# A change to a kernel

A Trainium2 kernel in raw Bass. Each change is traced through the code before it is run; then its result is given, and at the end why.

## The inputs

From the reference program:

~~~python
kernel_name = 'mk_seq_postln_d4_jaxref_r8_c8ce41'
~~~

The reference program's inputs, by name, type and shape:

~~~text
L0_attn_x: float32 [4, 512, 128]
L0_attn_QK: float32 [128, 128]
L0_attn_VO: float32 [128, 128]
L0_ffn_w1_w: float32 [512, 128]
L0_ffn_w1_s: float32 [512]
L0_ffn_w2_w: float32 [512, 128]
L0_ffn_w2_s: float32 [512]
L0_ffn_h1_w: float32 [512, 512]
L0_ffn_h1_s: float32 [512]
L0_ffn_h2_w: float32 [512, 512]
L0_ffn_h2_s: float32 [512]
L0_ffn_w3_w: float32 [128, 512]
L0_ffn_w3_s: float32 [128]
L1_attn_Wq: float32 [1024, 128]
L1_attn_Wk: float32 [256, 128]
L1_attn_Wv: float32 [256, 128]
L1_attn_Wo: float32 [128, 1024]
L1_ffn_fast_b: float32 [16, 16]
L1_ffn_w_fc: float32 [512, 128]
L1_ffn_w_proj: float32 [128, 512]
L1_ffn_u: float32 [512, 16]
L1_ffn_v: float32 [16, 128]
L1_ffn_gate: float32 []
L2_attn_W_attn: float32 [3072, 128]
L2_attn_b_attn: float32 [3072]
L2_attn_W_proj: float32 [128, 1024]
L2_attn_b_proj: float32 [128]
L2_ffn_Wg: float32 [128, 8]
L2_ffn_bg: float32 [8]
L2_ffn_W1: float32 [8, 128, 512]
L2_ffn_W2: float32 [8, 512, 128]
L2_ffn_W3: float32 [8, 128, 512]
L3_attn_Wq: float32 [128, 1024]
L3_attn_bq: float32 [1024]
L3_attn_Wk: float32 [128, 1024]
L3_attn_bk: float32 [1024]
L3_attn_Wv: float32 [128, 1024]
L3_attn_bv: float32 [1024]
L3_attn_Wo: float32 [1024, 128]
L3_attn_bo: float32 [128]
L3_ffn_router_W: float32 [128, 8]
L3_ffn_router_b: float32 [8]
L3_ffn_W1: float32 [8, 128, 512]
L3_ffn_b1: float32 [8, 512]
L3_ffn_W2: float32 [8, 512, 128]
L3_ffn_b2: float32 [8, 128]
~~~

## The kernel

This version passes the check below. Parts that the changes do not touch are left out, as marked.

~~~python
from collections import namedtuple
from contextlib import ExitStack
import numpy as np
import concourse.bass as bass
from concourse import mybir
FP32 = mybir.dt.float32
ALU = mybir.AluOpType
ACT = mybir.ActivationFunctionType
AX = mybir.AxisListType
P = 128
BATCH, T = 4, 512
NT = T // P
HID = 512
NM = HID // P
HD = 64
NH = 16
NPAIR = NH // 2
NKV = 4
NE = 8
RANK = 16
EPS = 1e-5
NEG = -1.0e38
BIG = 3.0e38
KEEP = max(1, int(T * 0.2)) - 1
ROUND = 12582912.0
SLOT = 3 * HID
NSLOT = 3
KB = 4
OWN = 8
CHUNK = 3 * 512
Chunk = namedtuple("Chunk", "half first_query ragged pieces cols")
def score_chunks():
    def pack(half, first_query, ragged, keys, starts):
        at, out = 0, []
        for k in starts:
            w = HD // 2 - first_query - (k % (HD // 2) if ragged else 0)
            out.append((k, keys, w, at))
            at += keys * NH * w
        assert at <= CHUNK
        return Chunk(half, first_query, ragged, out, at)
# ... lines 41 to 44 left out
def transformer(nc, inp, out, last_stage=8):
    ctx = ExitStack()
    with ctx:
        def sb(name, cols, rows=P):
            return ctx.enter_context(nc.sbuf_tensor(name, [rows, cols], FP32))
        sems = []
        def sem(name):
            s = ctx.enter_context(nc.semaphore(name))
            sems.append(s)
            return s
# ... lines 55 to 95 left out
        AR, LENT = 24576, 2 * HID + 2 * NM * HID + NM * P
        arena = sb("arena", AR + LENT)
        top = [AR]
        def take(cols):
            a = arena[:, top[0]:top[0] + cols]
            top[0] += cols
            assert top[0] <= AR + LENT, top[0]
            return a
# ... lines 104 to 108 left out
        mx = take(NH * NT)
        nb = take(NH * NT)
        rsum = take(NH * NT)
        rinv = take(NH * NT)
        PRG = [take(2 * T) for _ in range(4)]
        PR = [PRG[j // 2][:, j % 2 * T:(j % 2 + 1) * T] for j in range(NT)]
        start = top[0]
        OT = take(T)
        QT = take(T)
        PT0 = take(NT * T)
        RB = take(T)
        RS = take(T)
        top[0] = start
        V = take(NT * NH * HD)
        QA = take(NPAIR * T)
        KA = take(NPAIR * T)
        PT = [take(2 * T) for _ in range(2)]
        BM = take(NT * T)
        SC = arena[:, 4 * NH * NT:4 * NH * NT + NT * T]
        KP = take(T)
        TK = take(16)
        assert top[0] <= AR
        top[0] = 0
        HA = take(NM * T)
        HB = take(NM * T)
        TMP = [take(T) for _ in range(2)]
        XS = [take(T) for _ in range(2)]
        HR = [take(T) for _ in range(3)]
        GT = take(T)
        L = take(NT * NE)
        L2 = take(NT * NE)
        F1 = take(NT * NE)
        F2 = take(NT * NE)
        EX = take(NT * NE)
        G = take(NT * NE)
        sm = take(8 * NT)
        top[0] = 0
        Q3 = [take(NH * HD) for _ in range(2)]
        K3 = [take(NH * HD) for _ in range(2)]
        PMX = take(NH * HD)
        PMN = take(NH * HD)
        KH = [take(NH * HD) for _ in range(2)]
        QN = take(NH * HD // 2)
        RD = QN
        AT = [take(NH * HD) for _ in range(2)]
        NB = take(NH * OWN)
        D3 = [take(CHUNK) for _ in range(5)]
        W3 = [take(CHUNK) for _ in range(2)]
        EA = take(HD * NH * OWN)
        top[0] = 0
        lat = take(HID)
        absw = take(HID)
        qw = take(HID)
        rows = take(16)
        uT = take(HID)
        vv = take(P)
        fbT = take(RANK)
        T1 = take(P)
        gate = take(1)
        psum = ctx.enter_context(nc.psum_tensor("psum", [P, 8, 512], FP32))
        psS = [psum[:, 0, :], psum[:, 1, :]]
        psT = psum[:, 2, :]
# ... lines 171 to 173 left out
        def tiles(a, n=P):
            return a.rearrange("p (a n) -> p a n", n=n)
# ... lines 176 to 193 left out
        with nc.Block() as block:
            @block.sync
            def _(sp):
                sp.dma_start(uT[0:RANK, :], inp["L1_ffn_u"]).then_inc(small_in, 16)
                sp.dma_start(vv[0:RANK, :], inp["L1_ffn_v"]).then_inc(small_in, 16)
                sp.dma_start(fbT[0:RANK, 0:RANK], inp["L1_ffn_fast_b"]).then_inc(small_in, 16)
                sp.dma_start(gate, inp["L1_ffn_gate"].partition_broadcast(P)).then_inc(small_in, 16)
                for m in range(NM + 1):
                    if m > 0:
                        sp.wait_ge(q_ready, m)
                    if m < NM:
                        sp.dma_start(lat[:, 0:P], inp["L1_ffn_w_fc"][m * P:(m + 1) * P, :]).then_inc(quant_in, 16)
                    else:
                        sp.dma_start(lat, inp["L1_ffn_w_proj"]).then_inc(quant_in, 16)
            @block.scalar
            def _(act):
                def load(dst, src):
                    act.dma_start(dst, src).then_inc(weights_in, 16)
                    n_w[0] += 16
                load(wqk0[:], inp["L0_attn_QK"])
# ... lines 214 to 244 left out
            @block.gpsimd
            def _(pool):
                nc.gpsimd.memset(ident[:], 0.0).then_inc(consts, 1)
                nc.gpsimd.memset(ustrict[:], 1.0).then_inc(consts, 1)
                nc.gpsimd.memset(ones[:], 1.0).then_inc(consts, 1)
                nc.gpsimd.memset(cmask[:], 0.0).then_inc(consts, 1)
                nc.gpsimd.memset(mhalf[:], -0.5).then_inc(consts, 1)
                for e in range(NE):
                    nc.gpsimd.memset(prio[:, e:e + 1], float(NE - e)).then_inc(consts, 1)
                for f in first:
                    nc.gpsimd.memset(f[:], 0.0).then_inc(consts, 1)
                pool.wait_ge(consts, 7 + NE)
                for f, far in zip(first, (-BIG, BIG)):
                    nc.gpsimd.memset(f[:].rearrange("p (h c) -> p h c", h=NH)[:, :, 0], far).then_inc(consts, 1)
                nc.gpsimd.affine_select(out=ident[:], in_=ident[:], compare_op=ALU.not_equal, fill=1.0,
                                        base=0, pattern=[[-1, P]], channel_multiplier=1).then_inc(consts, 1)
# ... lines 261 to 265 left out
            def _(dve):
                n = [0]
                def then(ins):
                    n[0] += 1
                    ins.then_inc(q_dve, 1)
                    dve.wait_ge(q_dve, n[0])
                for m in range(NM + 1):
# ... lines 273 to 287 left out
                    then(nc.vector.tensor_tensor(a, a, w, ALU.add))
                    nc.vector.tensor_scalar(q, a, rows[:, 1:2], None, ALU.mult).then_inc(q_ready, 1)
                dve.wait_ge(small_in, 64)
                dve.wait_ge(lr_pe, 1)
# ... lines 292 to 294 left out
                dve.wait_ge(q_pe, NM + 1)
                nc.vector.tensor_tensor(wfc[:], absw, psS[0], ALU.add).then_inc(q_out, 1)
                nc.vector.tensor_copy(wpj[:], psO).then_inc(q_out, 1)
                dve.wait_ge(fold_pe, 1)
                nc.vector.tensor_tensor(bo2[:], bp2[:], psN[:, 0:1], ALU.add).then_inc(q_out, 1)
            @block.tensor
            def _(pe):
# ... lines 302 to 324 left out
        def norm_sems(name):
            return {k: sem(f"{name}_{k}") for k in ("res", "resT", "stat", "aggr", "veps", "rstd", "x", "xps", "xT")}
        def attn_sems(name):
            return {k: sem(f"{name}_{k}") for k in (
                "q", "q_sb", "scores", "masked", "negmax", "probs", "xt", "pt", "pv", "rinv", "spread", "r", "r_sb", "OT",
                "proj")}
        def heads_sems(name):
            return {k: sem(f"{name}_{k}") for k in (
                "filled", "moved", "scores", "masked", "negmax", "probs", "rinv", "scaled", "xt", "pt", "pt_dve", "pv", "OT", "proj")}
        def ffn_sems(name):
            return {k: sem(f"{name}_{k}") for k in ("up", "act", "hid", "down")}
        def moe_sems(name):
            return {k: sem(f"{name}_{k}") for k in (
                "logits", "route", "exp", "gates", "gT", "gT_sb", "gb", "gb_sb", "up", "act", "hid", "downs")}
        w_in = [sem(f"w_in{j}") for j in range(NSLOT)]
        w0_in = sem("w0_in")
        def arrived(j):
            return w_in[j % NSLOT], 16 * sum(3 if i < NE else 2 for i in range(j % NSLOT, j + 1, NSLOT))
        nrm = norm_sems("norm")
        a0, a1, a2 = attn_sems("a0"), heads_sems("a1"), heads_sems("a2")
        f0, f1 = ffn_sems("f0"), ffn_sems("f1")
        m2, m3 = moe_sems("m2"), moe_sems("m3")
        pr_ = {k: sem(f"prune_{k}") for k in ("s0", "sc", "ff", "bias", "w", "step")}
        c3 = {k: sem(f"c3_{k}") for k in (
            "d", "e", "w", "den", "num", "attn", "proj", "qk", "qk_sb", "v", "kh", "prod", "chain", "rT",
            "own", "own_den", "own_w", "own_num", "q_ps", "neg")}
        def x_ready(eng, stage):
            if stage > 0:
                eng.wait_ge(nrm["xT"], stage)
        def norm_pe(pe, j):
            n = nrm
            pe.wait_ge(n["res"], j + 1)
            for i in range(NT):
                nc.tensor.transpose(psR[i], rT[:, i * P:(i + 1) * P], ident[:]).then_inc(n["resT"], 1)
            for i in range(NT):
                pe.wait_ge(n["x"], NT * j + i + 1)
                last = nc.tensor.transpose(psO[:, i * P:(i + 1) * P], x[:, i * P:(i + 1) * P], ident[:])
            last.then_inc(n["xps"], 1)
        def norm_act(act, j):
            n = nrm
            act.wait_ge(n["xps"], j + 1)
            nc.scalar.activation(xT[:], psO, ACT.Copy).then_inc(n["xT"], 1)
        def norm_dve(dve, j, f, done, value, scale=None, bias=None, twice=False):
            n = nrm
            if f is None:
                return norm_rows(dve, j)
            dve.wait_ge(done, value)
            op = ALU.mult if scale is not None else ALU.add
            by = scale if scale is not None else bias if bias is not None else 0.0
            if twice:
                nc.vector.scalar_tensor_tensor(rT[:], xT[:], 2.0, f, ALU.mult, ALU.add).then_inc(n["res"], 1)
            else:
                nc.vector.scalar_tensor_tensor(rT[:], f, by, xT[:], op, ALU.add).then_inc(n["res"], 1)
            norm_rows(dve, j)
        def norm_rows(dve, j):
# ... lines 380 to 386 left out
            dve.wait_ge(n["aggr"], NT * (j + 1))
            nc.vector.tensor_scalar(veps[:], tiles(mv[:], 2)[:, :, 1], EPS, None, ALU.add).then_inc(n["veps"], 1)
            dve.wait_ge(n["rstd"], j + 1)
            for i in range(NT):
                nc.vector.tensor_scalar(x[:, i * P:(i + 1) * P], psR[i], mv[:, 2 * i:2 * i + 1],
                                        rstd[:, i:i + 1], ALU.subtract, ALU.mult).then_inc(n["x"], 1)
        def norm_pool(pool, j):
            n = nrm
            pool.wait_ge(n["veps"], j + 1)
            nc.gpsimd.tensor_tensor(rstd[:], veps[:], mhalf[:], ALU.pow).then_inc(n["rstd"], 1)
        def attn_pe(pe):
            s = a0
# ... lines 399 to 422 left out
        def attn_act(act):
            s = a0
            act.wait_ge(s["q"], 1)
            nc.scalar.activation(QT, psN[:, 0:T], ACT.Copy).then_inc(s["q_sb"], 1)
            for u in range(NT):
                act.wait_ge(s["negmax"], u + 1)
                nc.scalar.activation(PR[u], psum[:, (0, 1, 6, 7)[u], :], ACT.Exp, bias=nb[:, u:u + 1],
                                     scale=float(P) ** -0.5, accum_out=rsum[:, u:u + 1]).then_inc(s["probs"], 1)
            for u in range(NT):
                act.wait_ge(s["xt"], u + 1)
                nc.scalar.activation(tiles(PT0, T)[:, :, u * P:(u + 1) * P], tiles(psum[:, (2, 5)[u % 2], :]), ACT.Copy)\
                    .then_inc(s["pt"], 1)
            act.wait_ge(s["r"], 1)
            nc.scalar.activation(RB, psN[:, 0:T], ACT.Copy).then_inc(s["r_sb"], 1)
        def attn_dve(dve):
            s = a0
            for u in range(NT):
                dve.wait_ge(s["scores"], u + 1)
                nc.vector.tensor_reduce(mx[:, u:u + 1], psum[:, (0, 1, 6, 7)[u], :], AX.X, ALU.max).then_inc(s["masked"], 1)
                dve.wait_ge(s["masked"], u + 1)
                nc.vector.tensor_scalar(nb[:, u:u + 1], mx[:, u:u + 1], -float(P) ** -0.5, None, ALU.mult)\
                    .then_inc(s["negmax"], 1)
            dve.wait_ge(s["probs"], NT)
            nc.vector.reciprocal(rinv[:, 0:NT], rsum[:, 0:NT]).then_inc(s["rinv"], 1)
            dve.wait_ge(s["pv"], 1)
            dve.wait_ge(s["r_sb"], 1)
            nc.vector.tensor_tensor(OT, psO, RB, ALU.mult).then_inc(s["OT"], 1)
        def attn_pool(pool):
            s = a0
            pool.wait_ge(s["rinv"], 1)
            nc.gpsimd.tensor_scalar(tiles(RS), rinv[:, 0:NT][:, :, None].to_broadcast([P, NT, P]), 1.0, 1.0,
                                    ALU.mult, ALU.mult).then_inc(s["spread"], 1)
        BS = [psum[:, j, :] for j in (0, 1, 4, 7)]
        BF = [psum[:, j, :] for j in (2, 5, 3, 6)]
        GS = [psum[:, 0:2, :], psum[:, 2:4, :]]
        GX = psum[:, 4:6, :]
        GO = [psum[:, 6, :], psum[:, 7, :]]
        LX, LO = 2, 3
        class Group:
            def __init__(self, i, p0, first_unit):
                self.i, self.p0, self.u0 = i, p0, first_unit
                self.n = (i + 1) * P
                self.pairs = T // self.n
                self.end = first_unit + 2 * self.pairs
                self.queries = slice(i * P, (i + 1) * P)
            def cols(self, j):
                return slice(j * self.n, (j + 1) * self.n)
        def in_groups(order):
            out = []
            for i in order:
                for p0 in range(0, NPAIR, T // ((i + 1) * P)):
                    out.append(Group(i, p0, out[-1].end if out else 0))
            assert out[-1].end == NT * NH
            return out
        def two(a):
            return a.rearrange("p (a n) -> p a n", a=2)
        class Heads:
            def __init__(self, stage, s, order, share, wq, wk, wv, wo, bias):
                self.stage, self.s, self.order, self.share = stage, s, order, share
                self.groups = in_groups(order)
                self.ng = len(self.groups)
                self.wq, self.wk, self.wv, self.wo, self.bias = wq, wk, wv, wo, bias
                self.vcols = NH * HD if share == 1 else NKV * HD
                qk = [("Q", p) for p in range(NPAIR)] + [("K", p) for p in range(NPAIR // share)]
                qk.sort(key=lambda f: (f[1], f[0] == "K"))
                self.fills = qk + [("V", j) for j in range(NT * max(1, self.vcols // 512))]
                self.n_qk = len(qk)
            def half_on_dve(self):
                return self.share > 1
        A1 = Heads(2, a1, (2, 0, 1, 3), 2, wq1, wk1, wv1, wo1, None)
        A2 = Heads(4, a2, (3, 2, 0, 1), 1, wa2[:, 0:NH * HD], wa2[:, NH * HD:2 * NH * HD], wa2[:, 2 * NH * HD:3 * NH * HD], wo2, ba2)
        def heads_pe(pe, A):
# ... lines 495 to 513 left out
            if A is A2:
                pe.wait_ge(pr_["bias"], NT)
            for t in range(A.ng + LO):
                if t < A.ng:
                    g = A.groups[t]
                    if t >= 2:
                        pe.wait_ge(s["masked"], A.groups[t - 2].end)
                    for j in range(g.pairs):
                        for half in range(2):
# ... lines 523 to 535 left out
        def heads_transpose(pe, A, b):
# ... lines 537 to 541 left out
            for j in range(g.pairs):
                for half in range(2):
                    unit = 2 * j + half
                    pe.wait_ge(s["scaled"], g.u0 + unit + 1)
                    for kt in range(g.i + 1):
                        c = j * g.n + kt * P
# ... lines 548 to 567 left out
        def heads_act(act, A):
            s = A.s
            for j, (kind, a) in enumerate(A.fills):
                act.wait_ge(s["filled"], j + 1)
                n, bias = 512, 0.0
                if kind == "V":
                    n = min(512, A.vcols)
                    dst = V[:, a * n:(a + 1) * n]
                else:
                    dst = (QA if kind == "Q" else KA)[:, a * T:(a + 1) * T]
                    if A.bias is not None:
                        c = a + (NPAIR if kind == "K" else 0)
                        bias = A.bias[:, c:c + 1]
                nc.scalar.activation(dst, BF[j % 4][:, 0:n], ACT.Identity, bias=bias).then_inc(s["moved"], 1)
            for t in range(A.ng + LO):
                if t < A.ng:
                    g = A.groups[t]
                    act.wait_ge(s["negmax"], t + 1)
                    for j in range(g.pairs):
                        for half in range(2):
                            pr, u = two(PRG[t % 4])[:, half, g.cols(j)], g.u0 + 2 * j + half
                            nc.scalar.activation(pr, pr, ACT.Exp, bias=nb[:, u:u + 1], scale=HD ** -0.5,
                                                 accum_out=rsum[:, u:u + 1]).then_inc(s["probs"], 1)
                b = t - LX
                if 0 <= b < A.ng:
                    n = A.groups[b].n * A.groups[b].pairs
                    act.wait_ge(s["xt"], b + 1)
                    if b >= 2:
                        act.wait_ge(s["pv"], b - 1)
                    if A.half_on_dve():
                        nc.scalar.activation(PT[b % 2][:, 0:n], GX[:, 0, 0:n], ACT.Copy).then_inc(s["pt"], 1)
                    else:
                        nc.scalar.activation(two(PT[b % 2])[:, :, 0:n], GX[:, :, 0:n], ACT.Copy).then_inc(s["pt"], 1)
                b = t - LO
                if not A.half_on_dve() and 0 <= b < A.ng:
                    g = A.groups[b]
                    act.wait_ge(s["pv"], b + 1)
                    nc.scalar.activation(tiles(QA, T)[:, g.p0:g.p0 + g.pairs, g.queries], tiles(GO[b % 2])[:, 0:g.pairs, :],
                                         ACT.Copy).then_inc(s["OT"], 1)
        def heads_dve(dve, A):
            s = A.s
            for t in range(A.ng + LO):
                if t < A.ng:
                    g = A.groups[t]
                    mask = cmask[:, T + P - g.n:T + P] if A is A1 else BM[:, g.i * T:g.i * T + g.n]
                    if A is A2 and g.p0 == 0:
                        dve.wait_ge(pr_["w"], A.order.index(g.i) + 1)
                    dve.wait_ge(s["scores"], t + 1)
                    if t >= 4:
                        dve.wait_ge(s["xt"], t - 3)
                    for j in range(g.pairs):
                        for half in range(2):
                            u = g.u0 + 2 * j + half
                            nc.vector.tensor_tensor_reduce(out=two(PRG[t % 4])[:, half, g.cols(j)],
                                                           in0=GS[t % 2][:, half, g.cols(j)], in1=mask,
                                                           scale=1.0, scalar=-BIG, op0=ALU.add, op1=ALU.max,
                                                           accum_out=mx[:, u:u + 1]).then_inc(s["masked"], 1)
                    dve.wait_ge(s["masked"], g.end)
                    nc.vector.tensor_scalar(nb[:, g.u0:g.end], mx[:, g.u0:g.end], -HD ** -0.5, None, ALU.mult)\
                        .then_inc(s["negmax"], 1)
                if 0 <= t - 1 < A.ng:
                    g = A.groups[t - 1]
                    dve.wait_ge(s["probs"], g.end)
                    nc.vector.reciprocal(rinv[:, g.u0:g.end], rsum[:, g.u0:g.end]).then_inc(s["rinv"], 1)
                if A is A2 and t < A.ng and A.groups[t].i != A.order[-1]:
                    g = A.groups[t]
                    for r in range(2 * g.p0, 2 * (g.p0 + g.pairs)):
                        prune_round(dve, A.order[A.order.index(g.i) + 1], r)
                b = t - LX
                if A.half_on_dve() and 0 <= b < A.ng:
                    n = A.groups[b].n * A.groups[b].pairs
                    dve.wait_ge(s["xt"], b + 1)
                    if b >= 2:
                        dve.wait_ge(s["pv"], b - 1)
                    nc.vector.tensor_copy(PT[b % 2][:, T:T + n], GX[:, 1, 0:n]).then_inc(s["pt_dve"], 1)
                b = t - LO
                if A.half_on_dve() and 0 <= b < A.ng:
                    g = A.groups[b]
                    dve.wait_ge(s["pv"], b + 1)
                    nc.vector.tensor_copy(tiles(QA, T)[:, g.p0:g.p0 + g.pairs, g.queries], tiles(GO[b % 2])[:, 0:g.pairs, :])\
                        .then_inc(s["OT"], 1)
        def heads_pool(pool, A):
            s = A.s
            for t in range(A.ng):
                g = A.groups[t]
                pool.wait_ge(s["rinv"], t + 1)
                for j in range(g.pairs):
                    for half in range(2):
                        u = g.u0 + 2 * j + half
                        pr = two(PRG[t % 4])[:, half, g.cols(j)]
                        nc.gpsimd.tensor_scalar(pr, pr, rinv[:, u:u + 1], 1.0, ALU.mult, ALU.mult).then_inc(s["scaled"], 1)
        def prune_scores_pe(pe):
            pe.wait_ge(a2["moved"], 2)
            for i in range(NT):
                nc.tensor.matmul(BS[i][:, 0:(i + 1) * P], QA[0:HD, i * P:(i + 1) * P], KA[0:HD, 0:(i + 1) * P],
                                 start=True, stop=True).then_inc(pr_["s0"], 1)
        def prune_sums_pe(pe):
            pe.wait_ge(pr_["step"], NT)
            for i in A2.order:
                for jt in range(i, -1, -1):
                    n = (jt + 1) * P
                    last = nc.tensor.matmul(BS[i][:, 0:n], ustrict[:] if jt == i else ones[:], SC[:, jt * T:jt * T + n],
                                            start=jt == i, stop=jt == 0, skip_group_check=True)
                last.then_inc(pr_["ff"], 1)
        def prune_pool(pool):
            for i in range(NT):
                pool.wait_ge(pr_["sc"], 2 + i)
                v = SC[:, i * T + i * P:i * T + (i + 1) * P]
                nc.gpsimd.affine_select(out=v, in_=v, compare_op=ALU.is_gt, fill=0.0, base=0,
                                        pattern=[[-1, P]], channel_multiplier=1).then_inc(pr_["step"], 1)
        prune_chain = sem("prune_chain")
        chained = [0]
        def then(dve, ins):
            chained[0] += 1
            ins.then_inc(prune_chain, 1)
            dve.wait_ge(prune_chain, chained[0])
        def prune_dve(dve):
            nc.vector.memset(tiles(SC, T)[:, :, 0:1], 0.0).then_inc(pr_["sc"], 1)
            for i in range(NT):
                dve.wait_ge(pr_["s0"], 1 + i)
                nc.vector.tensor_scalar(SC[:, i * T + 1:i * T + (i + 1) * P], BS[i][:, 1:(i + 1) * P], HD ** -0.5, 0.0,
                                        ALU.mult, ALU.max).then_inc(pr_["sc"], 1)
            for j, i in enumerate(A2.order):
                c = (i + 1) * P
                dve.wait_ge(pr_["ff"], j + 1)
                nc.vector.scalar_tensor_tensor(BM[:, i * T:i * T + c], BS[i][:, 0:c], -(HD ** 0.5), cmask[:, T + P - c:T + P],
                                               ALU.mult, ALU.add).then_inc(pr_["bias"], 1)
            dve.wait_ge(pr_["bias"], NT)
            for r in range(NH):
                prune_round(dve, A2.order[0], r)
        def prune_round(dve, i, r):
            c = (i + 1) * P
            W, K = BM[:, i * T:i * T + c], KP[:, 0:c]
# ... lines 701 to 706 left out
            elif r == ROUNDS:
                then(dve, nc.vector.scalar_tensor_tensor(K[:, i * P:c], ident[:], TAKEN, K[:, i * P:c], ALU.mult, ALU.min))
                then(dve, nc.vector.tensor_scalar(K, K, TAKEN / 2, NEG, ALU.is_gt, ALU.mult))
                nc.vector.tensor_tensor(W, W, K, ALU.add).then_inc(pr_["w"], 1)
                dve.wait_ge(pr_["w"], A2.order.index(i) + 1)
        ROUNDS = -(-KEEP // 8)
        TAKEN = 2 * NEG
# ... lines 714 to 743 left out
        def ffn0_act(act):
            s = f0
            for m in range(NM):
                act.wait_ge(s["up"], 2 * m + 1)
                if m >= 2:
                    act.wait_ge(s["hid"], m - 1)
                nc.scalar.activation(TMP[m % 2], up_bank(m, 0), ACT.Silu, scale=s_0[:, m:m + 1]).then_inc(s["act"], 1)
            for layer, h in enumerate((HB, HA)):
                for m in range(NM):
# ... lines 753 to 758 left out
        def ffn0_dve(dve):
            s = f0
            for m in range(NM):
                dve.wait_ge(s["up"], 2 * m + 2)
                dve.wait_ge(s["act"], m + 1)
                nc.vector.scalar_tensor_tensor(HA[:, m * T:(m + 1) * T], up_bank(m, 1), s_0[:, NM + m:NM + m + 1], TMP[m % 2],
                                               ALU.mult, ALU.mult).then_inc(s["hid"], 1)
        def ffn1_pe(pe):
            s = f1
            x_ready(pe, 3)
            for m in range(NM):
                if m >= 2:
                    pe.wait_ge(s["hid"], m - 1)
                nc.tensor.matmul(psS[m % 2], wfc[:, m * P:(m + 1) * P], xT[:], start=True, stop=True).then_inc(s["up"], 1)
            for m in range(NM):
                pe.wait_ge(s["hid"], m + 1)
                last = nc.tensor.matmul(psO, wpj[:, m * P:(m + 1) * P], HA[:, m * T:(m + 1) * T],
                                        start=m == 0, stop=m == NM - 1)
            last.then_inc(s["down"], 1)
        def ffn1_act(act):
            s = f1
            for m in range(NM):
                act.wait_ge(s["up"], m + 1)
                if m >= 2:
                    act.wait_ge(s["hid"], m - 1)
                nc.scalar.activation(TMP[m % 2], psS[m % 2], ACT.Relu).then_inc(s["act"], 1)
        def ffn1_dve(dve):
            s = f1
            for m in range(NM):
                dve.wait_ge(s["act"], m + 1)
                nc.vector.tensor_tensor(HA[:, m * T:(m + 1) * T], TMP[m % 2], psS[m % 2], ALU.mult).then_inc(s["hid"], 1)
        def moe_sp(sp, names, base):
            for e in range(NE):
                j = base + e
                if e >= NSLOT or base > 0:
                    sp.wait_ge(*slot_free(j))
                slot = stream[j % NSLOT]
                sp.dma_start(slot[:, 0:HID], inp[names[0]][e]).then_inc(w_in[j % NSLOT], 16)
                if len(names) == 3:
                    sp.dma_start(slot[:, HID:2 * HID], inp[names[2]][e]).then_inc(w_in[j % NSLOT], 16)
                sp.dma_start(tiles(slot[:, 2 * HID:3 * HID]), inp[names[1]][e].rearrange("(k p) n -> p k n", p=P))\
                    .then_inc(w_in[j % NSLOT], 16)
        def slot_free(j):
            k = j - NSLOT
            return (m2["downs"], (k + 1) * NM) if k < NE else (m3["downs"], (k - NE + 1) * NM)
        def up_bank(n, j):
            return psum[:, (0, 1, 6, 7)[2 * (n % 2) + j], :]
# ... lines 806 to 815 left out
            def spread(e):
                if e > 0:
                    pe.wait_ge(s["gb_sb"], e)
                for i in range(NT):
                    g = G[:, i * NE + e:i * NE + e + 1]
                    last = nc.tensor.matmul(psT[:, i * P:(i + 1) * P], g.to_broadcast([P, P]), ident[:],
                                            start=True, stop=True, is_transpose=True)
                last.then_inc(s["gb"], 1)
            def down(n):
                e, m = n // NM, n % NM
                slot = stream[(base + e) % NSLOT]
                pe.wait_ge(s["hid"], n + 1)
                if n == 0 and not top2:
                    pe.wait_ge(s["gT_sb"], 1)
                nc.tensor.matmul(psO, slot[:, 2 * HID + m * P:2 * HID + (m + 1) * P], HR[n % 3],
                                 start=n == 0, stop=top2 and n == NE * NM - 1).then_inc(s["downs"], 1)
# ... lines 832 to 857 left out
        def moe_act(act, s, top2):
            act.wait_ge(s["route"], 1)
            if top2:
                nc.scalar.activation(sm[:, 2 * NT:3 * NT], sm[:, 2 * NT:3 * NT], ACT.Exp).then_inc(s["exp"], 1)
            else:
                nc.scalar.activation(EX, L2, ACT.Exp).then_inc(s["exp"], 1)
                act.wait_ge(s["gT"], 1)
                nc.scalar.activation(GT[0:NE, :], psO[0:NE, :], ACT.Copy).then_inc(s["gT_sb"], 1)
            for n in range(NE * NM):
                e, m = n // NM, n % NM
                if m == 0 and not top2:
                    act.wait_ge(s["gb"], e + 1)
                    if e >= 2:
                        act.wait_ge(s["hid"], (e - 1) * NM)
                    nc.scalar.activation(XS[e % 2], psT, ACT.Copy).then_inc(s["gb_sb"], 1)
                act.wait_ge(s["up"], 2 * n + 1 if top2 else n + 1)
                if n >= 2:
# ... lines 875 to 877 left out
                else:
                    nc.scalar.activation(TMP[n % 2], up_bank(n // 2, n % 2), ACT.Relu, bias=b1_3[:, n:n + 1]).then_inc(s["act"], 1)
        moe_chain = {id(m2): sem("m2_chain"), id(m3): sem("m3_chain")}
        def moe_dve(dve, s, bg, top2):
            n_ = [0]
            chain = moe_chain[id(s)]
            def then(ins):
                n_[0] += 1
                ins.then_inc(chain, 1)
                dve.wait_ge(chain, n_[0])
            def over_tiles(a):
                return a[:, :, None].to_broadcast([P, NT, NE])
# ... lines 890 to 892 left out
            d, w1, w2 = sm[:, 2 * NT:3 * NT], sm[:, 3 * NT:4 * NT], sm[:, 4 * NT:5 * NT]
            def first_best(dst, src):
                then(nc.vector.tensor_reduce(m1, src, AX.X, ALU.max))
                then(nc.vector.tensor_tensor(dst, src, over_tiles(m1), ALU.is_equal))
                then(nc.vector.tensor_tensor(dst, dst, pr3, ALU.mult))
                then(nc.vector.tensor_reduce(mm, dst, AX.X, ALU.max))
                then(nc.vector.tensor_tensor(dst, dst, over_tiles(mm), ALU.is_equal))
            dve.wait_ge(s["logits"], 1)
            then(nc.vector.tensor_tensor(l3, tiles(psT[:, 0:NT * NE], NE), bg[:, None, :].to_broadcast([P, NT, NE]), ALU.add))
            if top2:
# ... lines 903 to 912 left out
                then(nc.vector.tensor_tensor(f23, f23, over_tiles(w2), ALU.mult))
                nc.vector.tensor_tensor(G, F1, F2, ALU.add).then_inc(s["gates"], 1)
            else:
                then(nc.vector.tensor_reduce(m1, l3, AX.X, ALU.max))
# ... lines 917 to 923 left out
            for n in range(NE * NM):
# ... lines 925 to 935 left out
                if top2:
                    nc.vector.tensor_tensor(HR[n % 3], TMP[n % 2], up_bank(n, 1), ALU.mult).then_inc(s["hid"], 1)
                else:
                    if m == 0:
                        dve.wait_ge(s["gb_sb"], e + 1)
                    nc.vector.tensor_tensor(HR[n % 3], TMP[n % 2], XS[e % 2], ALU.mult).then_inc(s["hid"], 1)
        psV = psum[:, 0:2, :].rearrange("p a n -> p (a n)")
        psM = [psum[:, 3, :], psum[:, 2, :]]
        psA = [psum[:, 4, :], psum[:, 5, :]]
        psD = [psum[:, 6, :], psum[:, 7, :]]
        scratch = psum[:, 2, :]
        HB_ = NH * HD // 2
        NC = len(chunks)
        NALL = NT * NC
        EARLY, LATE = len(early), len(early) + len(rect)
        Q0_AT, MAX_0, FINISH_0, V1_AT = NC - 1, 0, 3, 3
        PROJ_AT, RESIDUAL, FINISH_1 = EARLY, EARLY + 1, EARLY + 2
        FILL_AT = {EARLY + 2 + j: j for j in range(4)}
        MOVE_AT = {c + 1: j for c, j in FILL_AT.items()}
        SCAN, MAX_1 = EARLY + 6, EARLY + 8
        V0_AT = NC - 1
        own = [(r, h) for r in range(OWN) for h in range(NH)]
        OWN_STEPS = range(1, NC - 3)
        OWN_AT = {c: own[len(own) * j // len(OWN_STEPS):len(own) * (j + 1) // len(OWN_STEPS)] for j, c in enumerate(OWN_STEPS)}
        PARTS, PART = 4, HD // 4
        OWN_DEN = {NC - 3: (0, 1), NC - 2: (2, 3)}
        OWN_W = {NC - 2: (0, 1), NC - 1: (2, 3)}
        OWN_NUM = {NC - 1: (0, 1), 0: (2, 3)}
        def of_own(o):
            return EA[:, o * PART * NH * OWN:(o + 1) * PART * NH * OWN]
        def of_piece(buf, piece):
            k, nk, w, at = piece
            return buf[:, at:at + nk * NH * w].rearrange("p (k q h) -> p k q h", h=NH, k=nk)
        def keys_on(a, k, nk, w):
            v = a[:, NH * k:NH * (k + nk)].rearrange("p (k h) -> p k h", h=NH)
            return v[:, :, None, :].to_broadcast([P, nk, w, NH])
        def queries_on(a, ch, piece):
            k, nk, w, at = piece
            return a[:, NH * ch.first_query:NH * (ch.first_query + w)][:, None, :].to_broadcast([P, nk, NH * w])
        def qk_bank(tt, j):
            return psum[:, (4, 5, 3, 2)[j], :] if tt == 0 else scratch
        def fill_qk(pe, tt, j):
            if tt > 0:
                if j == 0:
                    pe.wait_ge(c3["d"], (tt - 1) * NC + EARLY)
                    if tt > 1:
                        pe.wait_ge(c3["rT"], tt - 1)
                elif j < 3:
                    pe.wait_ge(c3["kh"], 2 * tt + j)
                else:
                    pe.wait_ge(c3["qk_sb"], 4 * tt + 3)
            w, row, c = (wk3, wq3)[j // 2], 32 * (1 - j // 2), slice(j % 2 * 512, j % 2 * 512 + 512)
            ps = qk_bank(tt, j)
            nc.tensor.matmul(ps, xT[:, tt * P:(tt + 1) * P], w[:, c], start=True, stop=False)
            nc.tensor.matmul(ps, ones[row:row + 1, :], bqkv3[row:row + 1, c], start=False, stop=True)\
                .then_inc(c3["qk"], 1)
        def fill_v(pe, tt, j):
            c = slice(j * 512, (j + 1) * 512)
            nc.tensor.matmul(psV[:, c], xT[:, tt * P:(tt + 1) * P], wv3[:, c], start=True, stop=False)
            nc.tensor.matmul(psV[:, c], ones[64:65, :], bqkv3[64:65, c], start=False, stop=True).then_inc(c3["v"], 1)
        def project_out(pe, tt):
            s = c3
            pe.wait_ge(s["attn"], 2 * tt + 2)
            for f in range(NPAIR):
                last = nc.tensor.matmul(scratch[:, 0:P], wo3[:, f * P:(f + 1) * P], AT[tt % 2][:, f * P:(f + 1) * P],
                                        start=f == 0, stop=f == NPAIR - 1)
            last.then_inc(s["proj"], 1)
        def sum_chunk(ps, buf, n):
# ... lines 1004 to 1014 left out
            return last
        def sum_own(ps, o):
            for k in range(o * PART, (o + 1) * PART):
                rows = NH * min(OWN, HD - k)
                last = nc.tensor.matmul(ps[0][0:rows, 0:P], EA[:, k * NH * OWN:k * NH * OWN + rows], ident[:],
                                        start=False, stop=k == HD - 1, is_transpose=True, skip_group_check=True)
            return last
        def channel_pe(pe):
# ... lines 1023 to 1026 left out
            fill_v(pe, 0, 0)
            pe.wait_ge(s["kh"], 2)
            for n in range(NALL + 1):
                tt, c = n // NC, n % NC
# ... lines 1031 to 1035 left out
                    pe.wait_ge(s["e"], n + 1)
                    sum_chunk(psD, D3[n % 5], n).then_inc(s["den"], 1)
                if n > 0:
                    pe.wait_ge(s["w"], n)
                    sum_chunk(psA, W3[(n - 1) % 2], n - 1).then_inc(s["num"], 1)
                if n < NALL:
                    for o in OWN_DEN.get(c, ()):
                        pe.wait_ge(s["own"], (tt + 1) * len(own))
                        sum_own(psD, o).then_inc(s["own_den"], 1)
                if n >= NC - 1:
                    of = tt if c == NC - 1 else tt - 1
                    for o in OWN_NUM.get(c, ()):
                        pe.wait_ge(s["own_w"], of * PARTS + o + 1)
                        sum_own(psA, o).then_inc(s["own_num"], 1)
                if n == NALL:
                    break
                if c == V1_AT:
                    if tt > 0:
                        pe.wait_ge(s["w"], tt * NC)
                        pe.wait_ge(s["own_w"], tt * PARTS)
                    fill_v(pe, tt, 1)
                if c == PROJ_AT and tt > 0:
                    pe.wait_ge(s["d"], tt * NC + EARLY)
                    project_out(pe, tt - 1)
                if c in FILL_AT and tt + 1 < NT:
                    fill_qk(pe, tt + 1, FILL_AT[c])
                if c == V0_AT and tt + 1 < NT:
                    pe.wait_ge(s["w"], tt * NC + LATE)
                    pe.wait_ge(s["own_w"], tt * PARTS + PARTS // 2)
                    fill_v(pe, tt + 1, 0)
            project_out(pe, NT - 1)
        def channel_act(act):
            s = c3
            def move_qk(tt, j):
                dst = (K3, Q3)[j // 2][tt % 2]
                act.wait_ge(s["qk"], 4 * tt + j + 1)
                if tt >= 2:
                    act.wait_ge(s["prod"], (tt - 1) * NC)
                nc.scalar.activation(dst[:, j % 2 * 512:j % 2 * 512 + 512], qk_bank(tt, j), ACT.Copy,
                                     scale=HD ** -0.5 if j < 2 else 1.0).then_inc(s["qk_sb"], 1)
                if j < 2:
                    by_head = KH[tt % 2].rearrange("p (h c) -> p c h", h=NH)[:, j * HD // 2:(j + 1) * HD // 2, :]
                    nc.scalar.activation(by_head, qk_bank(tt, j).rearrange("p (c h) -> p c h", h=NH), ACT.Copy, scale=HD ** -0.5)\
                        .then_inc(s["kh"], 1)
            def own_scores(tt, c):
                by_key = EA.rearrange("p (k n) -> p k n", k=HD)
                keys = KH[tt % 2].rearrange("p (h k) -> p h k", h=NH)
                if c == min(OWN_AT):
                    act.wait_ge(s["kh"], 2 * tt + 2)
                    act.wait_ge(s["neg"], tt + 1)
                    if tt > 0:
                        act.wait_ge(s["own_num"], tt * PARTS)
                for r, h in OWN_AT[c]:
                    j = r * NH + h
                    nc.scalar.activation(by_key[:, 0:HD - r, j], keys[:, h, 0:HD - r], ACT.Exp, bias=NB[:, j:j + 1],
                                         scale=Q3[tt % 2][:, j:j + 1]).then_inc(s["own"], 1)
            for j in range(4):
                move_qk(0, j)
            act.wait_ge(s["qk_sb"], 4)
            for n in range(NALL):
                tt, c = n // NC, n % NC
                cols = chunks[c].cols
                act.wait_ge(s["d"], n + 1)
                nc.scalar.activation(D3[n % 5][:, 0:cols], D3[n % 5][:, 0:cols], ACT.Exp).then_inc(s["e"], 1)
                if c == Q0_AT and tt + 1 < NT:
                    act.wait_ge(s["qk_sb"], 4 * tt + 8)
                    act.wait_ge(s["d"], (tt + 1) * NC)
                    nc.scalar.activation(psM[0], Q3[(tt + 1) % 2][:, 0:HB_], ACT.Copy).then_inc(s["q_ps"], 1)
                if tt + 1 < NT and c in MOVE_AT:
                    move_qk(tt + 1, MOVE_AT[c])
                if c in OWN_AT:
                    own_scores(tt, c)
        def channel_pool(pool):
            s = c3
            for n in range(NALL):
                tt, c = n // NC, n % NC
                ch = chunks[c]
                if c == 0:
                    pool.wait_ge(s["qk_sb"], 4 * tt + 4)
                if n >= 5:
                    pool.wait_ge(s["w"], n - 4)
                    pool.wait_ge(s["den"], n - 4)
                q_half = Q3[tt % 2][:, ch.half * HB_:(ch.half + 1) * HB_]
                for piece in ch.pieces:
                    k, nk, w, at = piece
                    q = queries_on(q_half, ch, piece).rearrange("p k (q h) -> p k q h", h=NH)
                    last = nc.gpsimd.tensor_tensor(of_piece(D3[n % 5], piece), q, keys_on(K3[tt % 2], k, nk, w), ALU.mult)
                last.then_inc(s["prod"], 1)
        def channel_dve(dve):
            s = c3
            chain = [0]
            def then(ins):
                chain[0] += 1
                ins.then_inc(s["chain"], 1)
                dve.wait_ge(s["chain"], chain[0])
            def scan_keys(tt):
                dve.wait_ge(s["kh"], 2 * tt + 2)
                for dst, f, op in ((PMX, first[0], ALU.max), (PMN, first[1], ALU.min)):
                    last = nc.vector.tensor_tensor_scan(dst, f[:], KH[tt % 2], 0.0, ALU.add, op)
                then(last)
            def maxima(tt, half):
                if tt == 0 or half == 1:
                    dve.wait_ge(s["qk_sb"], 4 * tt + 4)
                else:
                    dve.wait_ge(s["q_ps"], tt)
                r = slice(half * HD // 2, (half + 1) * HD // 2)
                m, low = (a.rearrange("p (c h) -> p c h", h=NH) for a in (psM[half], QN))
                mx, mn = (a.rearrange("p (h c) -> p c h", h=NH)[:, ::-1, :][:, r, :] for a in (PMX, PMN))
                nc.vector.tensor_tensor(low, m, mn, ALU.mult)
                then(nc.vector.tensor_tensor(m, m, mx, ALU.mult))
                then(nc.vector.tensor_tensor(psM[half], psM[half], QN, ALU.max))
                if half == 0:
                    if tt > 0:
                        dve.wait_ge(s["own"], tt * len(own))
                    nc.vector.tensor_scalar(NB, psM[0][:, 0:NH * OWN], -1.0, None, ALU.mult).then_inc(s["neg"], 1)
            def subtract(n):
                ch = chunks[n % NC]
                dve.wait_ge(s["prod"], n + 1)
                for piece in ch.pieces:
                    k, nk, w, at = piece
                    d = D3[n % 5][:, at:at + nk * NH * w].rearrange("p (k n) -> p k n", k=nk)
                    last = nc.vector.tensor_tensor(d, d, queries_on(psM[ch.half], ch, piece), ALU.subtract)
                last.then_inc(s["d"], 1)
            def weigh(n):
                tt, c = n // NC, n % NC
                dve.wait_ge(s["e"], n + 1)
                if c == 0:
                    dve.wait_ge(s["v"], 2 * tt + 1)
                if c == LATE:
                    dve.wait_ge(s["v"], 2 * tt + 2)
                if n >= 2:
                    dve.wait_ge(s["num"], n - 1)
                for piece in chunks[c].pieces:
                    k, nk, w, at = piece
                    last = nc.vector.tensor_tensor(of_piece(W3[n % 2], piece), of_piece(D3[n % 5], piece),
                                                   keys_on(psV, k, nk, w), ALU.mult)
                last.then_inc(s["w"], 1)
                for o in OWN_W.get(c, ()):
                    dve.wait_ge(s["own_den"], tt * PARTS + o + 1)
                    e = of_piece(of_own(o), (0, PART, OWN, 0))
                    nc.vector.tensor_tensor(e, e, keys_on(psV, o * PART, PART, OWN), ALU.mult).then_inc(s["own_w"], 1)
            def finish(tt, half):
                done = tt * NC + (EARLY if half == 1 else NC)
                dve.wait_ge(s["den"], done)
                if half == 0:
                    dve.wait_ge(s["own_den"], (tt + 1) * PARTS)
                then(nc.vector.reciprocal(RD, psD[half]))
                dve.wait_ge(s["num"], done)
                if half == 0:
                    dve.wait_ge(s["own_num"], (tt + 1) * PARTS)
                if tt >= 2:
                    dve.wait_ge(s["proj"], tt - 1)
                nc.vector.tensor_tensor(AT[tt % 2][:, half * HB_:(half + 1) * HB_], RD, psA[half], ALU.mult)\
                    .then_inc(s["attn"], 1)
                dve.wait_ge(s["attn"], 2 * tt + 2 - half)
            def residual(tt):
                t = slice(tt * P, (tt + 1) * P)
                dve.wait_ge(s["proj"], tt + 1)
                done = nrm["res"] if tt == NT - 1 else s["rT"]
                nc.vector.scalar_tensor_tensor(rT[:, t], scratch[:, 0:P], bo3[:, 0:1], xT[:, t], ALU.add, ALU.add)\
                    .then_inc(done, 1)
# ... lines 1197 to 1223 left out
        with nc.Fori(0, BATCH) as b:
            with nc.Block() as block:
                @block.sync
                def _(sp):
# ... lines 1228 to 1232 left out
                    for dst, src in ffn0_weights:
                        sp.dma_start(dst, src).then_inc(w0_in, 16)
                    sp.wait_ge(nrm["x"], 8 * NT)
                    y = out[bass.ds(b, 1)].rearrange("o (i p) d -> p (o i) d", p=P)
# ... lines 1237 to 1263 left out
                def _(act):
                    act.wait_ge(x0["xps"], 1)
                    nc.scalar.activation(xT[:], psO, ACT.Copy).then_inc(x0["xT"], 1)
                    attn_act(act)
                    norm_act(act, 0)
# ... lines 1269 to 1301 left out
                @block.gpsimd
                def _(pool):
                    attn_pool(pool)
                    norm_pool(pool, 0)
# ... lines 1306 to 1319 left out
_TRANSPOSED = ["L0_ffn_w1_w", "L0_ffn_w2_w", "L0_ffn_h1_w", "L0_ffn_h2_w", "L0_ffn_w3_w", "L1_attn_Wq", "L1_attn_Wk",
               "L1_attn_Wv", "L1_attn_Wo", "L1_ffn_u", "L1_ffn_fast_b", "L2_attn_W_attn", "L2_attn_W_proj"]
_BY_FEATURE_TILE = ["L0_ffn_w1_s", "L0_ffn_w2_s", "L0_ffn_h1_s", "L0_ffn_h2_s", "L0_ffn_w3_s", "L2_attn_b_attn",
                    "L2_attn_b_proj", "L3_attn_bo", "L3_ffn_b1"]
_BY_CHANNEL = ["L3_attn_Wq", "L3_attn_bq", "L3_attn_Wk", "L3_attn_bk", "L3_attn_Wv", "L3_attn_bv"]
_LAST_FIRST = ["L3_attn_Wq", "L3_attn_bq"]
def kernel(**inputs):
# ... lines 1327 to 1330 left out
    for name, a in inputs.items():
# ... lines 1332 to 1344 left out
        aps[name] = nc.dram_tensor(f"in_{name}", a.shape, mybir.dt.from_np(a.dtype), kind="ExternalInput").ap()
    out = nc.dram_tensor("out_x", (BATCH, T, P), FP32, kind="ExternalOutput").ap()
# ... lines 1347 to 1350 left out
~~~

## The check

Each version is built for the chip and then run in the instruction-level simulator with its race detector on. The run must end, and the outputs must be finite and agree with the reference within bounds. A version can fail by a data race, a semaphore race, a deadlock, NaN or inf, wrong values, a read of memory that it has not written, or a refusal by the build. The simulator fills memory that was never written with NaN and refuses most reads of bytes that still belong to an earlier tile.

## Change 1, to the kernel above

~~~diff
--- before.py
+++ after.py
@@ -147,11 +147,12 @@
         K3 = [take(NH * HD) for _ in range(2)]
         PMX = take(NH * HD)
         PMN = take(NH * HD)
-        KH = [take(NH * HD) for _ in range(2)]
+        KH = take(NH * HD)
         QN = take(NH * HD // 2)
         RD = QN
         AT = [take(NH * HD) for _ in range(2)]
         NB = take(NH * OWN)
+        VS = take(NH * HD)
         D3 = [take(CHUNK) for _ in range(5)]
         W3 = [take(CHUNK) for _ in range(2)]
         EA = take(HD * NH * OWN)
@@ -347,7 +348,7 @@
         pr_ = {k: sem(f"prune_{k}") for k in ("s0", "sc", "ff", "bias", "w", "step")}
         c3 = {k: sem(f"c3_{k}") for k in (
             "d", "e", "w", "den", "num", "attn", "proj", "qk", "qk_sb", "v", "kh", "prod", "chain", "rT",
-            "own", "own_den", "own_w", "own_num", "q_ps", "neg")}
+            "own", "own_den", "own_w", "own_num", "q_ps", "neg", "v_sb")}
         def x_ready(eng, stage):
             if stage > 0:
                 eng.wait_ge(nrm["xT"], stage)
@@ -948,7 +949,7 @@
         NC = len(chunks)
         NALL = NT * NC
         EARLY, LATE = len(early), len(early) + len(rect)
-        Q0_AT, MAX_0, FINISH_0, V1_AT = NC - 1, 0, 3, 3
+        Q0_AT, MAX_0, FINISH_0, V1_AT = NC - 1, 0, 4, 3
         PROJ_AT, RESIDUAL, FINISH_1 = EARLY, EARLY + 1, EARLY + 2
         FILL_AT = {EARLY + 2 + j: j for j in range(4)}
         MOVE_AT = {c + 1: j for c, j in FILL_AT.items()}
@@ -959,8 +960,9 @@
         OWN_AT = {c: own[len(own) * j // len(OWN_STEPS):len(own) * (j + 1) // len(OWN_STEPS)] for j, c in enumerate(OWN_STEPS)}
         PARTS, PART = 4, HD // 4
         OWN_DEN = {NC - 3: (0, 1), NC - 2: (2, 3)}
-        OWN_W = {NC - 2: (0, 1), NC - 1: (2, 3)}
-        OWN_NUM = {NC - 1: (0, 1), 0: (2, 3)}
+        OWN_W = {0: (0, 1), 1: (2, 3)}
+        OWN_NUM = {NC - 1: (0, 1), 1: (2, 3)}
+        VS_AT = {4: 0, 5: 1}
         def of_own(o):
             return EA[:, o * PART * NH * OWN:(o + 1) * PART * NH * OWN]
         def of_piece(buf, piece):
@@ -1048,11 +1050,13 @@
                         pe.wait_ge(s["own_w"], of * PARTS + o + 1)
                         sum_own(psA, o).then_inc(s["own_num"], 1)
                 if n == NALL:
+                    for o in OWN_NUM[1]:
+                        pe.wait_ge(s["own_w"], (NT - 1) * PARTS + o + 1)
+                        sum_own(psA, o).then_inc(s["own_num"], 1)
                     break
                 if c == V1_AT:
                     if tt > 0:
                         pe.wait_ge(s["w"], tt * NC)
-                        pe.wait_ge(s["own_w"], tt * PARTS)
                     fill_v(pe, tt, 1)
                 if c == PROJ_AT and tt > 0:
                     pe.wait_ge(s["d"], tt * NC + EARLY)
@@ -1061,7 +1065,6 @@
                     fill_qk(pe, tt + 1, FILL_AT[c])
                 if c == V0_AT and tt + 1 < NT:
                     pe.wait_ge(s["w"], tt * NC + LATE)
-                    pe.wait_ge(s["own_w"], tt * PARTS + PARTS // 2)
                     fill_v(pe, tt + 1, 0)
             project_out(pe, NT - 1)
         def channel_act(act):
@@ -1074,14 +1077,13 @@
                 nc.scalar.activation(dst[:, j % 2 * 512:j % 2 * 512 + 512], qk_bank(tt, j), ACT.Copy,
                                      scale=HD ** -0.5 if j < 2 else 1.0).then_inc(s["qk_sb"], 1)
                 if j < 2:
-                    by_head = KH[tt % 2].rearrange("p (h c) -> p c h", h=NH)[:, j * HD // 2:(j + 1) * HD // 2, :]
+                    by_head = KH.rearrange("p (h c) -> p c h", h=NH)[:, j * HD // 2:(j + 1) * HD // 2, :]
                     nc.scalar.activation(by_head, qk_bank(tt, j).rearrange("p (c h) -> p c h", h=NH), ACT.Copy, scale=HD ** -0.5)\
                         .then_inc(s["kh"], 1)
             def own_scores(tt, c):
                 by_key = EA.rearrange("p (k n) -> p k n", k=HD)
-                keys = KH[tt % 2].rearrange("p (h k) -> p h k", h=NH)
+                keys = K3[tt % 2].rearrange("p (k h) -> p h k", h=NH)
                 if c == min(OWN_AT):
-                    act.wait_ge(s["kh"], 2 * tt + 2)
                     act.wait_ge(s["neg"], tt + 1)
                     if tt > 0:
                         act.wait_ge(s["own_num"], tt * PARTS)
@@ -1103,6 +1105,11 @@
                     nc.scalar.activation(psM[0], Q3[(tt + 1) % 2][:, 0:HB_], ACT.Copy).then_inc(s["q_ps"], 1)
                 if tt + 1 < NT and c in MOVE_AT:
                     move_qk(tt + 1, MOVE_AT[c])
+                if c in VS_AT:
+                    cols = slice(VS_AT[c] * 512, VS_AT[c] * 512 + 512)
+                    act.wait_ge(s["v"], 2 * tt + 1 + VS_AT[c])
+                    act.wait_ge(s["own_w"], tt * PARTS)
+                    nc.scalar.activation(VS[:, cols], psV[:, cols], ACT.Copy).then_inc(s["v_sb"], 1)
                 if c in OWN_AT:
                     own_scores(tt, c)
         def channel_pool(pool):
@@ -1121,6 +1128,17 @@
                     q = queries_on(q_half, ch, piece).rearrange("p k (q h) -> p k q h", h=NH)
                     last = nc.gpsimd.tensor_tensor(of_piece(D3[n % 5], piece), q, keys_on(K3[tt % 2], k, nk, w), ALU.mult)
                 last.then_inc(s["prod"], 1)
+                if tt > 0:
+                    for o in OWN_W.get(c, ()):
+                        weigh_own(pool, tt - 1, o)
+            for o in range(PARTS):
+                weigh_own(pool, NT - 1, o)
+        def weigh_own(pool, tt, o):
+            s = c3
+            pool.wait_ge(s["v_sb"], 2 * tt + 2)
+            pool.wait_ge(s["own_den"], tt * PARTS + o + 1)
+            e = of_piece(of_own(o), (0, PART, OWN, 0))
+            nc.gpsimd.tensor_tensor(e, e, keys_on(VS, o * PART, PART, OWN), ALU.mult).then_inc(s["own_w"], 1)
         def channel_dve(dve):
             s = c3
             chain = [0]
@@ -1131,7 +1149,7 @@
             def scan_keys(tt):
                 dve.wait_ge(s["kh"], 2 * tt + 2)
                 for dst, f, op in ((PMX, first[0], ALU.max), (PMN, first[1], ALU.min)):
-                    last = nc.vector.tensor_tensor_scan(dst, f[:], KH[tt % 2], 0.0, ALU.add, op)
+                    last = nc.vector.tensor_tensor_scan(dst, f[:], KH, 0.0, ALU.add, op)
                 then(last)
             def maxima(tt, half):
                 if tt == 0 or half == 1:
@@ -1170,10 +1188,6 @@
                     last = nc.vector.tensor_tensor(of_piece(W3[n % 2], piece), of_piece(D3[n % 5], piece),
                                                    keys_on(psV, k, nk, w), ALU.mult)
                 last.then_inc(s["w"], 1)
-                for o in OWN_W.get(c, ()):
-                    dve.wait_ge(s["own_den"], tt * PARTS + o + 1)
-                    e = of_piece(of_own(o), (0, PART, OWN, 0))
-                    nc.vector.tensor_tensor(e, e, keys_on(psV, o * PART, PART, OWN), ALU.mult).then_inc(s["own_w"], 1)
             def finish(tt, half):
                 done = tt * NC + (EARLY if half == 1 else NC)
                 dve.wait_ge(s["den"], done)
~~~

### Trace

1. The hunks in order.
   - Arena: `KH` goes from two 1024-column buffers to one; `VS` (1024 columns) is added after `NB`.
   - Semaphore `v_sb` joins `c3`.
   - `FINISH_0` 3 → 4.
   - `OWN_W` moves to chunks 0 and 1, `OWN_NUM`'s second half from chunk 0 to 1, and `VS_AT = {4: 0, 5: 1}` is new.
   - PE: a tail loop for own parts 2, 3 at `n == NALL`; two `own_w` waits before `fill_v` go.
   - ACT: `KH` loses its index; `own_scores` reads `K3` and loses its `kh` wait; copies from `psV` to `VS` are added.
   - Pool: `weigh_own` is added, for the previous `tt`, with four calls after the loop.
   - DVE: `scan_keys` reads the single `KH`; the own weighing is removed.

2. Space and addresses. Columns: Q3 0–2047, K3 2048–4095, PMX/PMN to 6143, KH 6144–7167, QN to 7679, AT to 9727, NB to 9855, VS 9856–10879, then D3. Growth is −1024 + 1024 = 0, so D3, W3 and EA keep their addresses. `rows = NH * min(OWN, HD - k)` still limits what PE sums of EA, whose never-computed tail sits on the same bytes. One semaphore more: the dictionaries and single semaphores give roughly 130, against the 256 on the core, of which some are reserved.

3. Does the single `KH` get overwritten too early? `move_qk(tt+1, 0)` writes it at c = EARLY+3 of `tt`. Its only remaining printed reader is `scan_keys(tt)`, placed by `SCAN` in the previous tile (for tt = 0, before the loop, as far as names tell; the DVE loop is left out). `then(last)` makes DVE wait for the second scan, and the first is ahead of it on a strict FIFO. Later `d` increments follow it, and ACT has done `act.wait_ge(s["d"], n + 1)` by then. Closed by that wait.

4. `own_scores` now uses `K3[tt % 2].rearrange("p (k h) -> p h k", h=NH)`. K3 holds bank columns c·16+h scaled by HD^-0.5; KH held the same values head-major. `keys[:, h, 0:HD-r]` therefore has equal values at stride 16. Who orders the read behind the write, with the `kh` wait gone? For tt = 0, `act.wait_ge(s["qk_sb"], 4)`; for tt ≥ 1, `act.wait_ge(s["qk_sb"], 4 * tt + 8)` at c = NC-1 of the previous tile. The next writer of that K3 slot is ACT itself, with `move_qk(tt+2, 0)` at c = EARLY+3 of the next tile, behind its wait on `own_num` at c = 1, which PE raises only after waiting `own`. Closed.

5. Waits lost with the removed DVE block: `own_den`, before the EA multiply. `weigh_own` carries it: `pool.wait_ge(s["own_den"], tt * PARTS + o + 1)`. PE incremented it after waiting `own` at (tt+1)·128, so ACT's EA writes and PE's denominator reads both precede Pool's write. Operands: EA and VS are SBUF, so GpSimd touches no PSUM; shapes are [P,16,8,16] on both sides (2048 columns), the form of the existing product.

6. VS: writer ACT at c = 4 and 5, after `v` ≥ 2tt+1 and 2tt+2. `fill_v(tt,0)` is number 2tt+1 and `fill_v(tt,1)` number 2tt+2 on one engine, so the counts match. The reader waits `v_sb` ≥ 2tt+2. Overwriting in the next tile waits `own_w` ≥ tt·4, all four readings of the tile before. `cols` is rebound to a slice there, but `cols = chunks[c].cols` resets it each trip.

7. The removed `own_w` waits before `fill_v`. psV is no longer read by own weighing, but ACT's VS copies read it. `fill_v(tt+1, 0)` on bank 0 at c = NC-1: PE has passed `pe.wait_ge(s["e"], n + 1)`, and ACT's exp for that chunk is behind the c = 4 copy in a FIFO queue. Besides, at that c PE waits `own_w` ≥ 4tt+1, which needs `v_sb`. `fill_v(tt, 1)` at c = 3 of the next tile is covered likewise. DVE's reads keep their `w` waits.

8. Deadlock around the tile end, tile 0 into tile 1. PE at n = NC-1 has issued den for n and num for n-1, then waits `own_w` ≥ 1. Pool must reach n = NC: it needs `qk_sb` ≥ 8, `w` and `den` ≥ NC-4. PE has den up to NC. The fills end at c = EARLY+5; `Q0_AT` = NC-1 needs all moves earlier in ACT order, so EARLY+6 < NC-1 and the fills are past. Pool issues its product, then parts 0 and 1: `own_den` parts 0, 1 came at NC-3 and `v_sb` 2 at c = 5. PE goes on. No cycle.

9. Chunk 1 of tile 1. ACT after exp waits `own_num` ≥ 4. PE at n = NC+1 needs `e` NC+2 (already given), `w` NC+1 (weigh of chunk 0) and `own_w` 3, 4. Pool at c = 1 gives the latter after its product, whose `w`/`den` need is NC-3. DVE's weigh of chunk 0 needs `e` NC+1, `v` 3 and `num` NC-1, all earlier. Does `finish(0, 0)` block DVE before that weigh? Formerly it sat at 3 and needed own sums after the weigh of chunk NC-1; now it sits at 4 and needs chunk 0's. Both shifted by one, so the relation holds whatever the lag in the left-out loop. At c = 4 ACT's wait for `own_w` 4 is met by Pool's c = 1.

10. Last tile. n = NALL-1 waits `own_w` 13 and 14, from Pool's calls after its loop. At n = NALL, c = 0 has no `OWN_NUM` entry now; the tail waits 15 and 16, sums parts 2, 3, then breaks, so `own_num` reaches 16. For n = 1 of tile 0, `n >= NC - 1` keeps it out.

11. Accumulation: between parts 0, 1 and 2, 3 of psA[0] (bank 4) PE now also starts chunk 0 of the next tile, numerator psA[1], bank 5 if early chunks are half 1, as `finish`'s `EARLY if half == 1` implies. A start clears bits only in its own bank. Chunk EARLY reopens bank 4, and the attn-related ordering there lies in left-out lines 1031–1035.

12. PSUM banks. At c = 4 ACT reads bank 0 (`VS[:, cols], psV[:, cols]`) while DVE's `weigh` of nearby chunks reads bank 0 through `keys_on(psV, ...)`. Nothing orders the two. No bytes are written, so this is no data hazard and the values agree. But the Trainium skill's page on PSUM says ScalarE-read with VectorE-read on one bank and quadrant raises `PSUM_COLLISION` on the chip. Whether the simulator's detector counts read against read is not settled by any printed line. At c = 5 bank 1 is copied, while DVE's waits for the second half of `v` begin only at LATE.

13. Weighing. Every dependency of the moved work closes with a wait, counts reach 16, and values are unchanged. The riskiest new access is the VS copy out of psV: against PE's refill it closes by `pe.wait_ge(s["e"], n + 1)` and the `own_w` wait at NC-1. The open point is the bank 0 read beside DVE's read. A detector of conflicting accesses would normally need a write, so a pass is the forecast, with a bank conflict the main alternative.

Verdict before the run: it passes the check (chance of passing: 69 in 100).

### Result

The version failed with a data race.

~~~text
PsumBankConflict: PSUM bank conflict (core 0): Activation READ(psum) and the earlier DVE READ(psum) both use PSUM bank 0, partitions 0-31, and nothing orders them: the earlier instruction is DVE instruction #770 and engine Activation is only synchronized with DVE instructions through #768.
Prior Instruction I-7518 : DVE TensorTensor out=[dt.float32@arena_set+19456:[[30208, 128], [1, 640]]] in=[dt.float32@arena_set+14848:[[30208, 128], [1, 640]], dt.float32@psum_set+192:[[4096, 128], [16, 2], [0, 20], [1, 16]]] op=AluOpType.mult  update:S[c3_w]++1
Current Instruction I-5523 : ACT Activation wait:S[c3_own_w]>=0 out=[dt.float32@arena_set+9856:[[30208, 128], [1, 512]]] in=[dt.float32@psum_set:[[4096, 128], [1, 512]], 0, 1, 0] func=ActivationFunctionType.Copy  update:S[c3_v_sb]++1
~~~

## Trying a fix

Step 12 found it: at c = 4 ACT's copy, I-5523, and DVE's weigh, I-7518, both read bank 0, unordered. The bank 0 copy must follow `w` = tt * NC + LATE and precede PE's refill at NC-1, so NC-2 suits it.

~~~diff
--- before.py
+++ after.py
@@ -963,5 +963,5 @@
         OWN_W = {0: (0, 1), 1: (2, 3)}
         OWN_NUM = {NC - 1: (0, 1), 1: (2, 3)}
-        VS_AT = {4: 0, 5: 1}
+        VS_AT = {5: 1, NC - 2: 0}
         def of_own(o):
             return EA[:, o * PART * NH * OWN:(o + 1) * PART * NH * OWN]
@@ -1109,4 +1109,6 @@
                     cols = slice(VS_AT[c] * 512, VS_AT[c] * 512 + 512)
                     act.wait_ge(s["v"], 2 * tt + 1 + VS_AT[c])
+                    if VS_AT[c] == 0:
+                        act.wait_ge(s["w"], tt * NC + LATE)
                     act.wait_ge(s["own_w"], tt * PARTS)
                     nc.scalar.activation(VS[:, cols], psV[:, cols], ACT.Copy).then_inc(s["v_sb"], 1)
~~~

The `w` wait puts bank 0's copy behind DVE's reads; `e` at NC-1 holds PE's refill behind it. Bank 1's copy at 5 precedes DVE's reads from LATE through `e`, and follows earlier ones through `v`. Pool still waits for both `v_sb` counts. The new risk is a cycle if DVE's left-out loop weighs very late; Pool's reuse wait on `w` likely excludes that. A hidden second fault also remains possible. Chance of passing: 83 in 100.

The patched version passed the check.

The run confirms that moving the bank 0 copy to NC-2 behind `w` clears the conflict and ends without deadlock; it was not run on a chip. The patch cures the fault and keeps `VS` and Pool's weighing, but gives up the early copy. "must follow" is too strong: the copy could also precede the tile's first `weigh`, with DVE waiting on `v_sb`. The forecast's "likely" rested on the left-out DVE loop.

## Why change 1 failed

The rule that decides the case comes from the message and the Trainium skill's page on PSUM: two engines on one bank and quadrant collide, reads against reads included.

Before the change, DVE did both `weigh` and the own weighing, so one in-order queue held all these reads of `psV`. The page's measurements show this pairing, when the two accesses overlap, raising the error and mostly returning wrong data, so on a chip the result would be at risk wherever the copy and `weigh` overlap (not run).

The trace in hindsight. Step 12 quoted the right rule, but only after it had held that "this is no data hazard and the values agree". The page it cites says that colliding readers mostly get wrong data.

Step 13 went wrong decisively with "A detector of conflicting accesses would normally need a write". That was assumed without a source, while the rule that step 12 had just quoted includes two reads.

Step 12 also left the pair vague as "nearby chunks". The printed waits sufficed: at c = 4 the copy waits for `d`, `v` and `own_w`, and at those counts none of the three shows that `weigh` had finished reading, as the wait on `w` in the patched version does. Five `D3` buffers let `subtract` run ahead of `weigh`.

The counts in steps 2, 5 and 10 hold on recount. The patched version passed, so no second fault showed behind this one.

To carry over. When a change gives a PSUM bank a reader on a second engine, look for a wait that orders it against the first engine's reads of that bank and quadrant; two reads are enough for a collision.
